# A change to a kernel

A Trainium2 kernel in raw Bass. Each change is traced through the code before it is run; then its result is given, and at the end why.

## The inputs

From the reference program:

~~~python
kernel_name = 'mk_vit_tower_d2_tok_img1024_r4_897436'
~~~

The reference program's inputs, by name, type and shape:

~~~text
x: float32 [32, 3, 96, 96]
L0_tok_W_lin: float32 [256, 768]
L0_tok_b_lin: float32 [256]
L0_tok_class_token: float32 [1, 1, 256]
L0_tok_position_embeddings: float32 [1, 37, 256]
L0_attn_cond_in_W: float32 [256, 128]
L0_attn_rot_theta: float32 [64]
L0_attn_cond_norm_w: float32 [128]
L0_attn_delta_W: float32 [128, 784]
L0_attn_qkv_ramp_logit: float32 [3, 256]
L0_attn_beta_ramp_logit: float32 [16]
L0_attn_ctrl_W: float32 [256, 1056]
L0_attn_ctrl_b: float32 [1056]
L0_attn_q_conv_w: float32 [256, 4]
L0_attn_k_conv_w: float32 [256, 4]
L0_attn_v_conv_w: float32 [256, 4]
L0_attn_out_norm_w: float32 [16]
L0_attn_out_proj_W: float32 [256, 256]
L0_attn_out_proj_b: float32 [256]
L0_ffn_w1: float32 [1024, 256]
L0_ffn_conv_w: float32 [1024, 1, 3]
L0_ffn_conv_b: float32 [1024]
L0_ffn_w2: float32 [256, 1024]
L1_attn_Wq: float32 [16, 16, 256]
L1_attn_bq: float32 [16, 16]
L1_attn_Wk: float32 [16, 16, 256]
L1_attn_bk: float32 [16, 16]
L1_attn_Wv: float32 [16, 16, 256]
L1_attn_bv: float32 [16, 16]
L1_ffn_gate_w: float32 [32, 256]
L1_ffn_gate_bias: float32 [32]
L1_ffn_w_gate: float32 [32, 128, 256]
L1_ffn_w_up: float32 [32, 128, 256]
L1_ffn_w_down: float32 [32, 256, 128]
L1_ffn_sh_gate: float32 [256, 256]
L1_ffn_sh_up: float32 [256, 256]
L1_ffn_sh_down: float32 [256, 256]
~~~

## The kernel

This version passes the check below. Parts that the changes do not touch are left out, as marked.

~~~python
from contextlib import ExitStack
import numpy as np
import concourse.bass as bass
from concourse import mybir
F32, F16, BF16 = mybir.dt.float32, mybir.dt.float16, mybir.dt.bfloat16
ALU = mybir.AluOpType
ACT = mybir.ActivationFunctionType
AX = mybir.AxisListType.X
B, S, D, H = 32, 37, 256, 16
DH = D // H
T = B * S
NP = S - 1
FK = 3 * 16 * 16 // 128
NCH = 4
BC = B // NCH
CH = BC * S
HG, HJ = 4, 4
BW = 128
HID = 1024
FC = HID // 128
NE, NX = 32, 34
NT = (T + 127) // 128
TP = NT * 128
LAST = T - (NT - 1) * 128
BP = B // 2
HALF = T // 2
HT = (HALF + 127) // 128
LEAD = 4
MAGIC = 12582912.0
# ... lines 30 to 32 left out
TWO_PI_HI, TWO_PI_LO = 6.28125, 0.0019353071795864769
SMALL = {}
_at = 0
for _n, _w in [("cb", 6), ("cw", 24), ("gb", 2), ("dbb", 1), ("opb", 2), ("fcw", 24), ("fcb", 8), ("bq", 2),
               ("bk", 2), ("bv", 2), ("blin", 2), ("cls", 2), ("pos", 2 * S), ("theta", 1), ("cnw", 1), ("onw", 1)]:
    SMALL[_n] = (_at, _at + _w)
    _at += _w
NSMALL = _at
EVENTS = (
# ... lines 42 to 48 stand in the diff
    + ["states", "csq", "crec", "chh", "chl", "dbh", "dbl"]
    + ["conv", "post", "qksq", "qkrec", "kqh", "kql", "vh", "vl"]
    + ["decay", "km", "rload", "u", "bcopy", "ucopy", "later", "added", "prodq", "o", "qcol", "qadded", "ocopy", "oread",
       "osq", "oms", "ors", "on", "ogh", "ogl"]
    + ["wsum", "wq", "xabs", "am1", "mx1_tok", "xq", "fy", "fconv", "sil", "fabs", "am2", "mx2_tok", "scaled", "hq", "hqa", "wnorm", "wround", "mxpad", "taps"]
# ... lines 54 to 58 left out
def plan_tiles():
    place, count = {}, {"act": 0, "dve": 0, "f2": 0, "oq": 0}
    def add(key, who):
        count[who] += 1
        place[key] = (len(place), who, count[who])
    def norm(name, lead=None):
        for q in range(NCH + 1):
            if lead and q < NCH:
                lead(q)
            if q:
                add((name, "m", q - 1), "dve")
        add((name, "v"), "act")
# ... lines 71 to 92 stand in the diff
            add(("n2r", m, q), "dve")
    for n in range(5):
        add(("vT", n), "dve")
    for key in AORDER:
        add(key, "act" if key[0] == "A" else "dve")
    for g in range(len(GROUPS)):
        place[("R", g)] = (len(place), "row", GROUPS[g][1])
# ... lines 100 to 130 left out
GROUPS = [(t, min(t + 8, S)) for t in range(0, S, 8)]
# ... lines 132 to 174 left out
KK = 3 * DH
PROBE = {"s1": ("op", 1, NCH - 1), "s2": ("f2", 1, NCH - 1), "s3": ("OT", 7)}
ASPLIT = [6, 6, 5, 5, 5, 5]
ASTART = [sum(ASPLIT[:i]) for i in range(len(ASPLIT))]
# ... lines 179 to 184 left out
def tower(nc, a, out, probe=None):
    place = plan_tiles()
    order = list(place)
    with ExitStack() as ctx:
        def sb(name, shape, dt=F32):
            return ctx.enter_context(nc.sbuf_tensor(name, shape, dt))
        def sem(name):
            return ctx.enter_context(nc.semaphore(name))
        ev = {name: sem(name) for name in EVENTS}
        own = {e: sem("own_" + e) for e in ("act", "dve", "pool")}
        filled = {"act": sem("filled_act"), "dve": sem("filled_dve"), "f2": sem("filled_f2")}
        emptied = {"act": sem("emptied_act"), "dve": sem("emptied_dve"), "f2": sem("emptied_f2"), "row": ev["bcopy"], "oq": ev["oread"]}
        psum = ctx.enter_context(nc.psum_tensor("psum", [128, 8, 512], F32))
# ... lines 198 to 203 left out
        def bank(key):
            if key in moved:
                return banks[moved[key][0] % 8]
            return banks[router_bank[key] if key in router_bank else place[key][0] % 8]
        def who(key):
            return place[key][1]
        def nth(key):
            return place[key][2]
        def full(eng, key):
            eng.wait_ge(filled[who(key)], nth(key))
        hT = sb("hT", [128, 2, T])
        xh = sb("xh", [128, 2, TP], F16)
        xl = sb("xl", [128, 2, TP], F16)
        ident = sb("ident", [128, 128])
        identh = sb("identh", [128, 128], F16)
        mean_ones = sb("mean_ones", [128, 128])
        spread = sb("spread", [128, 128])
        hm4 = sb("hm4", [128, 4, 32])
        heads = sb("heads", [128, 4, 8, 16])
        hm = sb("hm", [128, 8])
# ... lines 224 to 230 stand in the diff
            n = int(np.prod(shape))
            words = n if dt == F32 else (n + 1) // 2
            assert at + words <= ARENA, (at, words)
            v = arena[0:parts, at:at + words]
            if dt != F32:
                v = v.bitcast(dt)
            names = "abcde"[:len(shape)]
            return v.rearrange(f"p ({' '.join(names)}) -> p {' '.join(names)}",
                               **{k: s for k, s in zip(names[1:], shape[1:])}) if len(shape) > 1 else v
        def sm(name, i=0, rows=slice(0, 128)):
            return small[rows, SMALL[name][0] + i:SMALL[name][0] + i + 1]
        def after(eng, key):
            eng.wait_ge(emptied[who(key)], nth(key))
        def cols(q, n=CH):
            return slice(q * n, (q + 1) * n)
        def seq(v):
            return v.rearrange("p (b s) -> p b s", s=S)
# ... lines 248 to 257 left out
        ctrlh = carve(0 + 16900, 2, 1056, dt=F16)
        ctrll = carve(1056 + 16900, 2, 1056, dt=F16)
        ctrl_raw = carve(19100, 2, 1056)
        cond_raw = carve(21212, 2, 2, BW)
        delta_raw = carve(21724, 800)
        ramp = carve(22524, 800)
        condh = carve(23324, 2, 2, BW, dt=F16)
        condl = carve(23580, 2, 2, BW, dt=F16)
        dwh = carve(14208, 800, dt=F16)
        dwl = carve(14608, 800, dt=F16)
        rp = carve(24640, T)
        rs_ = carve(25824, T)
        r1 = carve(27008, T)
        r2 = carve(28192, T)
        r3 = carve(29376, T)
        keep_mask = carve(30560, T)
        trig = carve(31744, 2, S)
        sinp = carve(31820, S)
        sinn = carve(31860, S)
        angk = carve(31900, 2, S)
        tpos = carve(31980, S)
        chh = carve(32020, T, dt=F16)
        chl = carve(32612, T, dt=F16)
        wout_raw = carve(43112, 2, D)
        wouth = carve(43624, 2, D, dt=F16)
        woutl = carve(43880, 2, D, dt=F16)
        post = carve(0, 6, T)
        pre = carve(7104, 2, T)
# ... lines 286 to 292 stand in the diff
        kql = carve(35708, 2, B, 2, S, dt=F16)
        vh = carve(38080, 2, T, dt=F16)
        vl = carve(39264, 2, T, dt=F16)
        gb = carve(40448, 2, HJ, S)
        AB = carve(19100, HJ, 2, S, S)
        bvt = carve(12032, S, HJ, DH)
        ASB = carve(0, 2, S, 128, parts=74)
        KM = carve(30052, 2, B, 2, S, dt=F16)
# ... lines 301 to 307 left out
        negident = carve(44300, 128)
# ... lines 309 to 356 left out
        t1 = carve(30016, HALF)
        ah = carve(30608, 2, HALF, dt=F16)
        al = carve(31200, 2, HALF, dt=F16)
        LG = 34352
        scr = carve(LG, NT, NE)
# ... lines 362 to 369 stand in the diff
        repl = carve(LG + 2960, NT, NE)
        wsel = carve(LG + 3280, NT, NE)
        wtot = carve(LG + 3600, 2, NT)
        res = carve(LG, HT, D)
        cT = carve(38016, T, parts=32)
        gwr = carve(44060, 2, NE)
# ... lines 376 to 382 stand in the diff
                c, h, p, i = TURNED[t]
                if turner(t) == name:
                    eng.wait_ge(ev["turned"], t + 1)
                    dst = (ks if i else qs)[:, 4 * c + p, 2 * CH * h:2 * CH * h + 2 * CH].rearrange("p (i t) -> p i t", i=2)
                    src = psum[0:64 + KK, turn_bank(t):turn_bank(t) + 2, 0:CH]
                    if name == "act":
                        eng.activation(dst, src, ACT.Copy).then_inc(ev["turned_act"], 1)
                    else:
                        eng.tensor_copy(dst, src).then_inc(ev["turned_dve"], 1)
# ... lines 392 to 413 left out
        GATE_UP, ACC = 3, (0, 1, 2, 7)
# ... lines 415 to 562 left out
                dve.tensor_scalar(t1v, up, AS / WS, None, ALU.mult).then_inc(ev["t1"], 1)
# ... lines 564 to 729 left out
        def _(sp):
# ... lines 731 to 765 left out
            if probe:
                after(sp, PROBE[probe])
                sp.dma_start(out, hT[:]).then_inc(ev["stored"], 16)
                sp.wait_ge(ev["stored"], 16)
        @block.gpsimd
        def _(pool):
            chain = [0]
            def link(ins, hold=True):
                chain[0] += 1
                ins.then_inc(own["pool"], 1)
                if hold:
                    pool.wait_ge(own["pool"], chain[0])
            link(pool.memset(ident[:], 1.0))
# ... lines 779 to 787 stand in the diff
            link(pool.affine_select(out=hm[:], in_=hm[:], pattern=[[16, 8]], compare_op=ALU.is_ge, fill=0.0, base=15,
                                 channel_multiplier=-1))
            link(pool.memset(hm4[:], 0.0))
            for m in range(4):
                link(pool.tensor_copy(hm4[:, m, 8 * m:8 * m + 8], hm[:]))
            link(pool.memset(heads[:], 1.0))
            for q in range(4):
                v = heads[32 * q:32 * q + 32]
                link(pool.affine_select(out=v, in_=v, pattern=[[-8, 4], [-1, 8], [0, 16]], compare_op=ALU.is_equal, fill=0.0,
                                     base=0, channel_multiplier=1))
            link(pool.memset(causal[:], 0.0))
            for r in (0, 64):
# ... lines 800 to 835 stand in the diff
                pool.wait_ge(ev["ucopy"], s_ + 1)
                if s_ < QROWS:
                    if s_ >= 2:
                        pool.wait_ge(ev["o"], s_ - 1)
                    w = s_ + 1
                    dst = prodq[:, s_ % 2, 0:HJ * DH * w].rearrange("p (j v s) -> p j v s", j=HJ, v=DH)
                    aq = AB[:, :, 1, s_, 0:w].unsqueeze(2).to_broadcast([128, HJ, DH, w])
                    pool.tensor_tensor(dst, aq, ut[:, :, :, 0:w], ALU.mult).then_inc(ev["prodq"], 1)
# ... lines 844 to 875 left out
        def _(act):
            chain = [0]
            def link(ins, hold=True):
                chain[0] += 1
                ins.then_inc(own["act"], 1)
                if hold:
                    act.wait_ge(own["act"], chain[0])
            def norm(name, split=True):
                if name != "ln2":
                    act.activation(warm[:, int(name[2]) - 1:int(name[2])], eps[:, 0:1], ACT.Sqrt)
                for q in range(NCH):
                    after(act, (name, "m", q))
                    act.activation(sq[:, :, cols(q)], xc[:, :, cols(q)], ACT.Square).then_inc(ev[name + "_sq"], 1)
                full(act, (name, "v"))
                act.activation(sd, bank((name, "v"))[:, 0:CH], ACT.Sqrt, bias=eps[:, 0:1]).then_inc(emptied["act"], 1)
                for q in range(NCH):
                    after(act, (name, "r", q))
                    if split:
                        act.activation(xh[:, :, cols(q)], xc[:, :, cols(q)], ACT.Copy).then_inc(ev[name + "_xh"], 1)
# ... lines 895 to 897 left out
            act.activation(wlinh, wlin, ACT.Copy).then_inc(ev["wlinh"], 1)
            for q in range(NCH):
                act.wait_ge(ev[f"l_x{q}"], 16)
                n = BC * NP
                act.activation(xth[:, :, cols(q, n)], xraw[:, :, cols(q, n)], ACT.Copy).then_inc(ev["xth"], 1)
            act.wait_ge(ev["ang"], 1)
            act.activation(trig, angk, ACT.Sin).then_inc(ev["trig"], 1)
            act.wait_ge(ev["l_delta"], 64)
            act.wait_ge(ev["consts"], 1)
            act.activation(ramp, ramp, ACT.Sigmoid).then_inc(ev["ramp"], 1)
            act.wait_ge(ev["l_cond"], 16)
# ... lines 909 to 970 stand in the diff
                    act.wait_ge(ev["kql"], 4)
                if j >= 2:
                    after(act, ("AT", j - 2, 6))
                for c in range(2):
                    for n in range(len(ASPLIT)):
                        full(act, ("A", j, c, n))
                        b0, nb = ASTART[n], ASPLIT[n]
                        src = bank(("A", j, c, n))[0:74, 0:nb * 74].rearrange("p (b g s) -> p g s b", b=nb, g=2)
                        dst = ASB[:, j % 2].rearrange("p s (g b) -> p g s b", g=HG)[:, 2 * c:2 * c + 2, :, b0:b0 + nb]
                        act.activation(dst, src, ACT.Copy).then_inc(emptied["act"], 1)
# ... lines 981 to 986 left out
            for s_ in range(S):
                act.wait_ge(ev["bcopy"], s_ + 1)
                act.activation(ut[:, :, :, s_], bvt[:, s_], ACT.Copy).then_inc(ev["ucopy"], 1)
# ... lines 990 to 1008 left out
            for i, g in enumerate(QGROUPS):
                t0, t1 = GROUPS[g]
# ... lines 1011 to 1100 left out
        def _(dve):
            chain = [0]
            def link(ins, hold=True):
                chain[0] += 1
                ins.then_inc(own["dve"], 1)
                if hold:
                    dve.wait_ge(own["dve"], chain[0])
            def norm(name, split=True, lead=None, meanwhile=None):
                for q in range(NCH + 1):
                    if lead and q < NCH:
                        lead(q)
                    if q:
                        full(dve, (name, "m", q - 1))
                        mean = bank((name, "m", q - 1))[:, 0:CH].unsqueeze(1).to_broadcast([128, 2, CH])
                        dve.tensor_tensor(xc[:, :, cols(q - 1)], hT[:, :, cols(q - 1)], mean, ALU.subtract).then_inc(
# ... lines 1116 to 1119 left out
                dve.reciprocal(sd, sd).then_inc(ev[name + "_rec"], 1)
                for q in range(NCH + 1):
                    if q < NCH:
                        full(dve, (name, "r", q))
                        dve.tensor_tensor(xc[:, :, cols(q)], xc[:, :, cols(q)], bank((name, "r", q))[
                            :, 0:CH].unsqueeze(1).to_broadcast([128, 2, CH]), ALU.mult).then_inc(emptied["dve"], 1)
                    if q and split:
                        dve.wait_ge(ev[name + "_xh"], q)
                        dve.tensor_tensor(xl[:, :, cols(q - 1)], xc[:, :, cols(q - 1)], xh[:, :, cols(q - 1)],
                                          ALU.subtract).then_inc(ev[name + "_xl"], 1)
                after(dve, (name, "r", NCH - 1))
            dve.wait_ge(ev["wlinh"], 1)
            dve.tensor_tensor(wlinl, wlin, wlinh, ALU.subtract).then_inc(ev["wlinl"], 1)
            n = BC * NP
            def low_images(q):
                dve.wait_ge(ev["xth"], q + 1)
                dve.tensor_tensor(xtl[:, :, cols(q, n)], xraw[:, :, cols(q, n)], xth[:, :, cols(q, n)],
# ... lines 1137 to 1158 stand in the diff
                    pc = small[:, pos0 + c * S + 1:pos0 + (c + 1) * S]
                    dve.tensor_tensor(seq(hT[:, c])[:, q * BC:(q + 1) * BC, 1:S],
                                              bank(("tok", c, q))[:, 0:n].rearrange("p (b s) -> p b s", s=NP),
                                              pc.unsqueeze(1).to_broadcast([128, BC, NP]), ALU.add).then_inc(emptied["dve"], 1)
                    after(dve, ("tok", c, q))
# ... lines 1164 to 1170 stand in the diff
                link(dve.tensor_scalar(sinp[64:128], trig[64:128, 1], -1.0, None, ALU.mult))
                link(dve.tensor_scalar(sinn, sinp, -1.0, None, ALU.mult))
                dve.wait_ge(ev["condh"], 1)
                dve.tensor_tensor(condl, cond_raw, condh, ALU.subtract).then_inc(ev["condl"], 1)
                dve.wait_ge(ev["ramp"], 1)
# ... lines 1176 to 1221 stand in the diff
                    ins = dve.scalar_tensor_tensor(for_, seq(p_)[:, :, 0:S - sh], sm("cw", 4 * m + i), for_,
                                                   ALU.mult, ALU.add)
                    if i:
# ... lines 1225 to 1235 stand in the diff
                dve.tensor_tensor(kql[:, m % 2, :, kq, :], seq(post[:, m]), kqh[:, m % 2, :, kq, :],
                                           ALU.subtract).then_inc(ev["kql"], 1)
            for m in range(4):
                for q in range(NCH):
                    full(dve, ("n2r", m, q))
                    dve.tensor_tensor(post[:, m, cols(q)], post[:, m, cols(q)],
                                              bank(("n2r", m, q))[:, 0:CH], ALU.mult).then_inc(emptied["dve"], 1)
# ... lines 1243 to 1248 left out
            for n_ in range(5):
                t0, nt = 8 * n_, min(8, S - 8 * n_)
                full(dve, ("vT", n_))
                beta = gb[:, 1, :, t0:t0 + nt].rearrange("p j t -> p t j").unsqueeze(3).to_broadcast([128, nt, HJ, DH])
                dve.tensor_tensor(bvt[:, t0:t0 + nt], bank(("vT", n_))[:, 0:nt * 64].rearrange(
                    "p (t j v) -> p t j v", j=HJ, v=DH), beta, ALU.mult).then_inc(emptied["dve"], 1)
                after(dve, ("vT", n_))
            def mask_keys(j, c):
                if j:
                    full(dve, ("A", j - 1, c, len(ASPLIT) - 1))
                for g_ in range(2):
# ... lines 1260 to 1264 left out
                    else:
                        link(ins, hold=False)
            dve.wait_ge(ev["vl"], 2)
            mask_keys(0, 0)
            mask_keys(0, 1)
            mask_keys(1, 0)
# ... lines 1271 to 1276 stand in the diff
                    s0, ns = at_group(n_)
                    full(dve, ("AT", j, n_))
                    dve.wait_ge(ev["decay"], j + 1)
                    dst = AB[:, j, :, s0:S, s0:s0 + ns]
                    dve.tensor_tensor(dst, bank(("AT", j, n_))[:, 0:ns * 74].rearrange(
                        "p (s i t) -> p i t s", i=2, t=S)[:, :, s0:S], dst, ALU.mult).then_inc(emptied["dve"], 1)
            after(dve, ("AT", HJ - 1, 6))
# ... lines 1284 to 1499 left out
        def _(pe):
            def fill(key):
                n = place[key][0]
                if key in moved:
                    after(pe, moved[key][1])
                elif n >= 8:
                    after(pe, order[n - 8])
                return bank(key)
            def product(dst, wh, wl, mh, ml, start, stop):
                pe.matmul(dst, wh, mh, start=start, stop=False)
                pe.matmul(dst, wh, ml, start=False, stop=False)
                return pe.matmul(dst, wl, mh, start=False, stop=stop)
            def norm(name, source, lead=None):
                for q in range(NCH + 1):
                    if lead and q < NCH:
                        lead(q)
                    if q:
                        x = q - 1
                        after(pe, source(x))
                        ps = fill((name, "m", x))[:, 0:CH]
# ... lines 1520 to 1522 left out
                bk = fill((name, "v"))
                for q in range(NCH):
                    pe.wait_ge(ev[name + "_sq"], q + 1)
                    ps = bk[32 * q:32 * q + 32, 0:CH]
                    pe.matmul(ps, mean_ones[:, 0:32], sq[:, 0, cols(q)], start=True, stop=False)
                    ins = pe.matmul(ps, mean_ones[:, 0:32], sq[:, 1, cols(q)], start=False, stop=True)
                ins.then_inc(filled[who((name, "v"))], 1)
                pe.wait_ge(ev[name + "_rec"], 1)
                for q in range(NCH):
                    rows = slice(32 * q, 32 * q + 32)
                    pe.matmul(fill((name, "r", q))[:, 0:CH], spread[rows], sd[rows], start=True, stop=True).then_inc(filled[who((name, "r", q))], 1)
            pe.wait_ge(ev["wlinl"], 1)
            n = BC * NP
            pe.wait_ge(ev["consts"], 1)
            def tokens(q):
                pe.wait_ge(ev["xtl"], q + 1)
                for c in range(2):
                    ps = fill(("tok", c, q))[:, 0:n]
                    for k in range(FK):
                        w = slice(c * 128, (c + 1) * 128)
                        ins = product(ps, wlinh[:, k, w], wlinl[:, k, w], xth[:, k, cols(q, n)],
                                      xtl[:, k, cols(q, n)], k == 0, k == FK - 1)
# ... lines 1545 to 1606 stand in the diff
                for q in range(NCH):
                    rows = slice(32 * q, 32 * q + 32)
                    pe.matmul(fill(("n2r", m, q))[:, 0:CH], heads[rows, m].rearrange("p i r -> p (i r)"), nrm[rows],
                              start=True, stop=True).then_inc(filled[who(("n2r", m, q))], 1)
            pe.wait_ge(ev["vl"], 2)
            for n_ in range(5):
                ps = fill(("vT", n_))
                for t in range(8 * n_, min(8 * n_ + 8, S)):
                    for hg in range(HG):
                        dst = ps[32 * hg:32 * hg + 32, 64 * (t % 8):64 * (t % 8) + 64]
                        pick = identh[:, 64 * (hg % 2):64 * (hg % 2) + 64]
                        pe.matmul(dst, seq(vh[:, hg // 2])[:, :, t], pick, start=True, stop=False)
                        ins = pe.matmul(dst, seq(vl[:, hg // 2])[:, :, t], pick, start=False, stop=True)
                ins.then_inc(filled[who(("vT", n_))], 1)
            for key in AORDER:
                ps = fill(key)
# ... lines 1623 to 1885 left out
    cb = f["L0_attn_ctrl_b"]
# ... lines 1887 to 1916 left out
~~~

## The check

Each version is built for the chip and then run in the instruction-level simulator with its race detector on. The run must end, and the outputs must be finite and agree with the reference within bounds. A version can fail by a data race, a semaphore race, a deadlock, NaN or inf, wrong values, a read of memory that it has not written, or a refusal by the build. The simulator fills memory that was never written with NaN and refuses most reads of bytes that still belong to an earlier tile. The race detector takes semaphore waits and drains, with what follows from them, as order. Queue order serves between TensorE's matmuls and transposes, except in the row-tile case below; on another engine it does not order a compute instruction's write after an earlier compute instruction's read, whatever the distance. It also counts as data races, when nothing orders them, two engines on one PSUM bank and 32-partition quadrant, reads included; two matmuls from different row tiles of one tiling mode into one bank and quadrant; and two Pool instructions in which different Q7 cores both read or both write the same 16 partitions, the cores being counted from each operand's start partition. A wait on an engine's compute instruction covers its earlier compute instructions. Most reads of SBUF or PSUM bytes last written under another tensor's name are refused, padding included.

## Change 1, to the kernel above

~~~diff
--- before.py
+++ after.py
@@ -42,7 +42,7 @@
     ["l_small", "l_wlin", "l_x0", "l_x1", "l_x2", "l_x3", "l_cond", "l_ctrl", "l_delta", "l_wout", "l_w1", "l_wqkv",
      "l_gw", "wraw0", "wraw1", "comb0", "comb1"]
     + ["stored", "comb_out"]
-    + ["consts", "ang", "trig", "ramp", "dw"]
+    + ["consts", "masks", "ang", "trig", "ramp", "dw"]
     + ["wlinh", "wlinl", "xth", "xtl", "condh", "condl", "ctrlh", "ctrll", "dwh", "dwl", "wouth", "woutl", "wqkh",
        "wqkl", "gwh", "gwl"]
     + [f"ln{i}_{k}" for i in range(1, 5) for k in ("sq", "rec", "xh", "xl")]
@@ -71,22 +71,27 @@
         for q in range(NCH):
             add((name, "r", q), "dve")
     norm("ln1", lambda q: [add(("tok", c, q), "dve") for c in range(2)])
-    for s in range(2):
-        for q in range(NCH):
-            add(("p", s, q), "act")
+    for h in range(2):
+        for s in range(2):
+            if h and s:
+                add(("g", 0, 0), "act")
+            for q in (2 * h, 2 * h + 1):
+                add(("p", s, q), "dve")
     for c in range(2):
         for q in range(NCH):
-            add(("g", c, q), "act")
+            if c or q:
+                add(("g", c, q), "act")
     add(("cv",), "act")
     for q in range(NCH):
-        add(("cr", q), "dve")
-    for q in range(NCH):
-        add(("db", q), "act")
-    for m in range(6):
+        add(("qkv", 0, q), "act")
+    for name in ("cr", "db"):
         for q in range(NCH):
+            add((name, q), "dve")
+    for m in range(1, 6):
+        for q in range(NCH):
+            if m == 1 and q == 2:
+                add(("dbT",), "act")
             add(("qkv", m, q), "act")
-        if m == 1:
-            add(("dbT",), "act")
     add(("n2",), "act")
     for m in range(4):
         for q in range(NCH):
@@ -224,7 +229,7 @@
         causal = sb("causal", [128, S])
         small = sb("small", [128, NSMALL])
         eps = sb("eps", [128, 7])
-        warm = sb("warm", [128, 4])
+        warm = sb("warm", [128, 8])
         ARENA = 44800
         arena = sb("arena", [128, ARENA])
         def carve(at, *shape, dt=F32, parts=128):
@@ -286,7 +291,6 @@
         acc = carve(9472, 2, T)
         squares = carve(33340, 4, T)
         nrm = carve(30052, CH)
-        dbf = carve(11840, T, parts=32)
         dbh = carve(13024, T, dt=F16, parts=32)
         dbl = carve(13616, T, dt=F16, parts=32)
         kqh = carve(33340, 2, B, 2, S, dt=F16)
@@ -362,8 +366,6 @@
         sc = carve(LG + 320, NT, NE)
         ps6 = carve(LG + 640, NT * 8, 6)
         gsc = carve(LG + 1120, NT, 8)
-        cmp1 = carve(LG + 1200, NT, 8, 8)
-        cmp2 = carve(LG + 1840, NT, 8, 8)
         rank = carve(LG + 2480, NT, 8)
         msk = carve(LG + 2560, NT, NE)
         top8 = carve(LG + 2880, NT, 8)
@@ -376,7 +378,6 @@
         gwh = carve(44124, 2, NE, dt=F16)
         gwl = carve(44156, 2, NE, dt=F16)
         gbias = carve(44188, NE)
-        lower = carve(44220, 8, 8)
         PT_BANK, O_BANK = 4, 6
         def stack(eng, name, turns):
             for t in turns:
@@ -779,9 +780,17 @@
             link(pool.affine_select(out=ident[:], in_=ident[:], pattern=[[-1, 128]], compare_op=ALU.is_equal, fill=0.0,
                                  base=0, channel_multiplier=1))
             link(pool.tensor_copy(identh[:], ident[:]))
-            link(pool.tensor_scalar(negident, ident[:], -1.0, None, ALU.mult))
             link(pool.memset(mean_ones[:], 1.0 / D))
             link(pool.memset(spread[:], 1.0 / 32))
+            for x, value in enumerate((1e-5, 1e-6, MAGIC, -MAGIC, 1.0 - MAGIC, 2.0, 1.0)):
+                link(pool.memset(eps[:, x:x + 1], value))
+            link(pool.memset(delta_raw[:, 3 * D:3 * D + 16], 0.0))
+            link(pool.memset(ramp[:, 3 * D:3 * D + 16], 0.0))
+            pool.iota(tpos, pattern=[[1, S]], base=0, channel_multiplier=0,
+                      allow_small_or_imprecise_dtypes=True).then_inc(ev["consts"], 1)
+            link(pool.memset(keep_mask, 1.0))
+            link(pool.memset(seq(keep_mask)[:, :, 0:1], 0.0))
+            link(pool.tensor_scalar(negident, ident[:], -1.0, None, ALU.mult))
             link(pool.memset(hm[:], 1.0))
             link(pool.affine_select(out=hm[:], in_=hm[:], pattern=[[-16, 8]], compare_op=ALU.is_ge, fill=0.0, base=0,
                                  channel_multiplier=1))
@@ -800,36 +809,26 @@
                 v = causal[r:r + 64, :]
                 link(pool.affine_select(out=v, in_=v, pattern=[[-1, S]], compare_op=ALU.is_ge, fill=NEG, base=0,
                                      channel_multiplier=1))
-            link(pool.memset(lower, 0.0))
-            link(pool.affine_select(out=lower, in_=lower, pattern=[[-1, 8], [1, 8]], compare_op=ALU.is_ge, fill=1.0,
-                                 base=0, channel_multiplier=0))
             link(pool.tensor_copy(identb, ident[:]))
             link(pool.tensor_copy(causalb, causal[:]))
-            for x in (xh, xl):
-                link(pool.memset(x[:, :, T:TP], 0.0))
-            link(pool.memset(eps[:, 0:1], 1e-5))
-            link(pool.memset(eps[:, 1:2], 1e-6))
-            link(pool.memset(eps[:, 2:3], MAGIC))
-            link(pool.memset(eps[:, 3:4], -MAGIC))
-            link(pool.memset(eps[:, 4:5], 1.0 - MAGIC))
-            link(pool.memset(eps[:, 5:6], 2.0))
-            link(pool.memset(eps[:, 6:7], 1.0))
-            link(pool.iota(tpos, pattern=[[1, S]], base=0, channel_multiplier=0, allow_small_or_imprecise_dtypes=True))
-            link(pool.memset(keep_mask, 1.0))
-            link(pool.memset(seq(keep_mask)[:, :, 0:1], 0.0))
-            link(pool.memset(delta_raw[:, 3 * D:3 * D + 16], 0.0))
-            pool.memset(ramp[:, 3 * D:3 * D + 16], 0.0).then_inc(ev["consts"], 1)
-            pool.wait_ge(ev["chl"], 1)
+            link(pool.memset(xh[:, :, T:TP], 0.0))
+            pool.memset(xl[:, :, T:TP], 0.0).then_inc(ev["masks"], 1)
+            pool.wait_ge(ev["chl"], NCH)
             pool.wait_ge(ev["dwl"], 1)
             after(pool, ("dbT",))
             dq = AB[:, :, 1]
-            link(pool.memset(AB, 1.0))
+            link(pool.memset(dq.rearrange("p j t s -> p j (t s)")[:, :, 0:S * S:S + 1], 1.0))
             for t in range(1, S):
                 gt = gb[:, 0, :, t:t + 1].to_broadcast([128, HJ, t])
                 link(pool.tensor_tensor(dq[:, :, t, 0:t], dq[:, :, t - 1, 0:t], gt, ALU.mult))
             for j in range(HJ):
-                bt = gb[:, 1, j, :].unsqueeze(2).to_broadcast([128, S, S])
-                pool.tensor_tensor(AB[:, j, 0], dq[:, j], bt, ALU.mult).then_inc(ev["decay"], 1)
+                for t0, t1 in ((0, 13), (13, 25), (25, S)):
+                    bt = gb[:, 1, j, t0:t1].unsqueeze(2).to_broadcast([128, t1 - t0, t1])
+                    ins = pool.tensor_tensor(AB[:, j, 0, t0:t1, 0:t1], dq[:, j, t0:t1, 0:t1], bt, ALU.mult)
+                    if t1 < S:
+                        link(ins, hold=False)
+                    else:
+                        ins.then_inc(ev["decay"], 1)
                 pool.wait_ge(ev["decay"], j + 1)
             after(pool, ("AT", HJ - 1, 6))
             for s_ in range(S):
@@ -909,62 +908,63 @@
             act.activation(condh, cond_raw, ACT.Copy).then_inc(ev["condh"], 1)
             act.wait_ge(ev["l_ctrl"], 16)
             act.activation(ctrlh, ctrl_raw, ACT.Copy).then_inc(ev["ctrlh"], 1)
-            act.wait_ge(ev["l_wout"], 16)
-            act.activation(wouth, wout_raw, ACT.Copy).then_inc(ev["wouth"], 1)
             norm("ln1")
             act.wait_ge(ev["dw"], 1)
             act.activation(dwh, delta_raw, ACT.Copy).then_inc(ev["dwh"], 1)
-            for i, dst in ((0, rp), (1, rs_)):
-                for q in range(NCH):
-                    full(act, ("p", i, q))
-                    act.activation(dst[:, cols(q)], bank(("p", i, q))[:, 0:CH], ACT.Copy).then_inc(emptied["act"], 1)
             for c in range(2):
                 for q in range(NCH):
                     full(act, ("g", c, q))
                     act.activation(gate[:, c, cols(q)], bank(("g", c, q))[:, 0:CH], ACT.Silu,
                                            bias=sm("gb", c)).then_inc(emptied["act"], 1)
-            act.wait_ge(ev["states"], 1)
-            act.activation(r2, r1, ACT.Square).then_inc(ev["csq"], 1)
+            act.activation(warm[:, 4:5], eps[:, 0:1], ACT.Sqrt)
+            for h in range(2):
+                act.wait_ge(ev["states"], h + 1)
+                act.activation(rp[:, cols(h, 2 * CH)], r1[:, cols(h, 2 * CH)], ACT.Square).then_inc(ev["csq"], 1)
             full(act, ("cv",))
             act.activation(r3[:, 0:CH], bank(("cv",))[:, 0:CH], ACT.Sqrt, scale=D / BW, bias=eps[:, 1:2]).then_inc(emptied["act"], 1)
-            after(act, ("cr", NCH - 1))
-            act.activation(chh, r1, ACT.Copy).then_inc(ev["chh"], 1)
+            for q in range(NCH):
+                after(act, ("cr", q))
+                act.activation(chh[:, cols(q)], r1[:, cols(q)], ACT.Copy).then_inc(ev["chh"], 1)
+            def projected(m, q):
+                full(act, ("qkv", m, q))
+                act.activation(pre[:, m % 2, cols(q)], bank(("qkv", m, q))[:, 0:CH], ACT.Identity,
+                                       bias=sm("cb", m)).then_inc(emptied["act"], 1)
+            act.wait_ge(ev["ln1_xl"], NCH)
+            for q in range(NCH):
+                projected(0, q)
             for q in range(NCH):
                 full(act, ("db", q))
-                act.activation(dbf[:, cols(q)], bank(("db", q))[0:32, 0:CH], ACT.Identity,
-                                       bias=sm("dbb", rows=slice(0, 32))).then_inc(emptied["act"], 1)
-                after(act, ("db", q))
-            act.activation(dbh, dbf, ACT.Copy).then_inc(ev["dbh"], 1)
+                act.activation(dbh[:, cols(q)], bank(("db", q))[0:32, 0:CH], ACT.Identity,
+                                       bias=sm("dbb", rows=slice(0, 32))).then_inc(ev["dbh"], 1)
+            for q in range(2):
+                projected(1, q)
+            full(act, ("dbT",))
+            act.activation(gb.rearrange("p i j t -> p t i j"),
+                                   bank(("dbT",))[:, 0:S * 8].rearrange("p (t i j) -> p t i j", i=2, j=HJ),
+                                   ACT.Sigmoid).then_inc(emptied["act"], 1)
             def through_silu(m):
                 act.wait_ge(ev["conv"], m + 1)
                 act.activation(post[:, m], acc[:, m % 2], ACT.Silu).then_inc(ev["post"], 1)
                 act.wait_ge(ev["post"], m + 1)
                 if m < 4:
                     act.activation(squares[:, m], post[:, m], ACT.Square).then_inc(ev["qksq"], 1)
-                else:
-                    act.activation(vh[:, m - 4], post[:, m], ACT.Copy).then_inc(ev["vh"], 1)
-            act.wait_ge(ev["ln1_xl"], NCH)
-            for m in range(6):
+                    return
+                if m == 5:
+                    full(act, ("n2",))
+                    act.activation(nrm, bank(("n2",))[:, 0:CH], ACT.Sqrt, bias=eps[:, 1:2]).then_inc(emptied["act"], 1)
+                act.activation(vh[:, m - 4], post[:, m], ACT.Copy).then_inc(ev["vh"], 1)
+            for m in range(1, 6):
                 if m >= 2:
                     act.wait_ge(ev["conv"], m - 1)
-                for q in range(NCH):
-                    full(act, ("qkv", m, q))
-                    act.activation(pre[:, m % 2, cols(q)], bank(("qkv", m, q))[:, 0:CH], ACT.Identity,
-                                           bias=sm("cb", m)).then_inc(emptied["act"], 1)
-                if m:
-                    through_silu(m - 1)
-                if m == 1:
-                    full(act, ("dbT",))
-                    act.activation(gb.rearrange("p i j t -> p t i j"),
-                                           bank(("dbT",))[:, 0:S * 8].rearrange("p (t i j) -> p t i j", i=2, j=HJ),
-                                           ACT.Sigmoid).then_inc(emptied["act"], 1)
-                    after(act, ("dbT",))
+                for q in range(2 if m == 1 else 0, NCH):
+                    projected(m, q)
+                through_silu(m - 1)
             through_silu(5)
-            full(act, ("n2",))
-            act.activation(nrm, bank(("n2",))[:, 0:CH], ACT.Sqrt, bias=eps[:, 1:2]).then_inc(emptied["act"], 1)
             for m in range(4):
                 after(act, ("n2r", m, NCH - 1))
                 act.activation(kqh[:, m % 2, :, 1 - m // 2, :], seq(post[:, m]), ACT.Copy).then_inc(ev["kqh"], 1)
+            act.wait_ge(ev["l_wout"], 16)
+            act.activation(wouth, wout_raw, ACT.Copy).then_inc(ev["wouth"], 1)
             for j in range(HJ):
                 if j == 0:
                     act.wait_ge(ev["vl"], 2)
@@ -1137,22 +1137,24 @@
                                            ALU.subtract).then_inc(ev["xtl"], 1)
                 dve.wait_ge(ev["xtl"], q + 1)
             low_images(0)
-            dve.wait_ge(ev["l_small"], 16)
-            dve.wait_ge(ev["consts"], 1)
-            ang, turns = r1[:, 0:2 * S].rearrange("p (i s) -> p i s", i=2), r2[:, 0:2 * S].rearrange("p (i s) -> p i s", i=2)
-            link(dve.tensor_scalar(ang[:, 0], tpos, sm("theta"), float(np.pi / 2), ALU.mult, ALU.add))
-            link(dve.tensor_scalar(ang[:, 1], tpos, sm("theta"), None, ALU.mult))
-            link(dve.tensor_scalar(turns, ang, float(1 / (2 * np.pi)), MAGIC, ALU.mult, ALU.add))
-            link(dve.tensor_scalar(turns, turns, -MAGIC, None, ALU.add))
-            link(dve.scalar_tensor_tensor(ang, turns, -TWO_PI_HI, ang, ALU.mult, ALU.add))
-            link(dve.scalar_tensor_tensor(ang, turns, -TWO_PI_LO, ang, ALU.mult, ALU.add))
-            dve.tensor_scalar(angk, ang, 3.1415925, -3.1415925, ALU.min, ALU.max).then_inc(ev["ang"], 1)
             pos0 = SMALL["pos"][0]
-            for c in range(2):
-                pc = small[:, pos0 + c * S:pos0 + (c + 1) * S]
-                link(dve.tensor_scalar(pc[:, 1:S], pc[:, 1:S], sm("blin", c), None, ALU.add))
-                link(dve.tensor_scalar(pc[:, 0:1], pc[:, 0:1], sm("cls", c), None, ALU.add))
-                link(dve.tensor_copy(seq(hT[:, c])[:, :, 0:1], pc[:, 0:1].unsqueeze(1).to_broadcast([128, B, 1])))
+            def angles():
+                dve.wait_ge(ev["l_small"], 16)
+                dve.wait_ge(ev["consts"], 1)
+                ang, turns = r1[:, 0:2 * S].rearrange("p (i s) -> p i s", i=2), r2[:, 0:2 * S].rearrange("p (i s) -> p i s", i=2)
+                link(dve.tensor_scalar(ang[:, 0], tpos, sm("theta"), float(np.pi / 2), ALU.mult, ALU.add))
+                link(dve.tensor_scalar(ang[:, 1], tpos, sm("theta"), None, ALU.mult))
+                link(dve.tensor_scalar(turns, ang, float(1 / (2 * np.pi)), MAGIC, ALU.mult, ALU.add))
+                link(dve.tensor_scalar(turns, turns, -MAGIC, None, ALU.add))
+                link(dve.scalar_tensor_tensor(ang, turns, -TWO_PI_HI, ang, ALU.mult, ALU.add))
+                link(dve.scalar_tensor_tensor(ang, turns, -TWO_PI_LO, ang, ALU.mult, ALU.add))
+                dve.tensor_scalar(angk, ang, 3.1415925, -3.1415925, ALU.min, ALU.max).then_inc(ev["ang"], 1)
+            def positions():
+                for c in range(2):
+                    pc = small[:, pos0 + c * S:pos0 + (c + 1) * S]
+                    link(dve.tensor_scalar(pc[:, 1:S], pc[:, 1:S], sm("blin", c), None, ALU.add))
+                    link(dve.tensor_scalar(pc[:, 0:1], pc[:, 0:1], sm("cls", c), None, ALU.add))
+                    link(dve.tensor_copy(seq(hT[:, c])[:, :, 0:1], pc[:, 0:1].unsqueeze(1).to_broadcast([128, B, 1])))
             def tok_evac(q):
                 for c in range(2):
                     full(dve, ("tok", c, q))
@@ -1164,7 +1166,13 @@
             def tok_lead(q):
                 if q + 1 < NCH:
                     low_images(q + 1)
+                if q == 0:
+                    angles()
+                    positions()
                 tok_evac(q)
+                if q == 2:
+                    dve.wait_ge(ev["ctrlh"], 1)
+                    dve.tensor_tensor(ctrll, ctrl_raw, ctrlh, ALU.subtract).then_inc(ev["ctrll"], 1)
             def small_inputs():
                 dve.wait_ge(ev["trig"], 1)
                 link(dve.tensor_copy(sinp, trig[:, 1]))
@@ -1176,46 +1184,56 @@
                 dve.scalar_tensor_tensor(delta_raw, delta_raw, sm("cnw"), ramp, ALU.mult, ALU.mult).then_inc(ev["dw"], 1)
                 dve.wait_ge(ev["dw"], 1)
             norm("ln1", lead=tok_lead, meanwhile=small_inputs)
-            dve.wait_ge(ev["ctrlh"], 1)
-            dve.tensor_tensor(ctrll, ctrl_raw, ctrlh, ALU.subtract).then_inc(ev["ctrll"], 1)
+            cosb, sinpb, sinnb = (x.unsqueeze(1).unsqueeze(1).to_broadcast([128, 2, BC, S])
+                                  for x in (trig[:, 0], sinp, sinn))
+            def half(x, h):
+                return x[:, cols(h, 2 * CH)].rearrange("p (i b s) -> p i b s", i=2, s=S)
+            def pair(i, h):
+                b0 = place[("p", i, 2 * h)][0] % 8
+                full(dve, ("p", i, 2 * h + 1))
+                return psum[:, b0:b0 + 2, 0:CH].rearrange("p i (b s) -> p i b s", s=S)
+            for h in range(2):
+                link(dve.tensor_tensor(half(r1, h), pair(0, h), cosb, ALU.mult), hold=False)
+                dve.tensor_tensor(half(r2, h), pair(0, h), sinnb, ALU.mult).then_inc(emptied["dve"], 2)
+                link(dve.tensor_tensor(half(r3, h), pair(1, h), sinpb, ALU.mult), hold=False)
+                dve.tensor_tensor(half(rp, h), pair(1, h), cosb, ALU.mult).then_inc(emptied["dve"], 2)
+            after(dve, ("p", 1, NCH - 1))
+            dve.wait_ge(own["dve"], chain[0])
+            dve.wait_ge(ev["masks"], 1)
+            for h in range(2):
+                t = cols(h, 2 * CH)
+                link(dve.tensor_tensor(r1[:, t], r1[:, t], r3[:, t], ALU.add), hold=False)
+                link(dve.tensor_tensor(r2[:, t], r2[:, t], rp[:, t], ALU.add))
+                link(dve.tensor_tensor_scan(r3[:, t], keep_mask[:, t], r1[:, t], 0.0, ALU.mult, ALU.add), hold=False)
+                link(dve.tensor_tensor_scan(rs_[:, t], keep_mask[:, t], r2[:, t], 0.0, ALU.mult, ALU.add))
+                link(dve.tensor_tensor(half(r1, h), half(r3, h), cosb, ALU.mult), hold=False)
+                link(dve.tensor_tensor(half(r2, h), half(rs_, h), sinnb, ALU.mult))
+                dve.tensor_tensor(r1[:, t], r1[:, t], r2[:, t], ALU.add).then_inc(ev["states"], 1)
+            dve.wait_ge(ev["states"], 2)
             dve.wait_ge(ev["dwh"], 1)
             dve.tensor_tensor(dwl, delta_raw, dwh, ALU.subtract).then_inc(ev["dwl"], 1)
-            dve.wait_ge(ev["wouth"], 1)
-            dve.tensor_tensor(woutl, wout_raw, wouth, ALU.subtract).then_inc(ev["woutl"], 1)
-            after(dve, ("p", 1, NCH - 1))
-            def by_pos(x):
-                return x.unsqueeze(1).to_broadcast([128, B, S])
-            cosb, sinpb, sinnb = by_pos(trig[:, 0]), by_pos(sinp), by_pos(sinn)
-            link(dve.tensor_tensor(seq(r1), seq(rp), cosb, ALU.mult))
-            link(dve.tensor_tensor(seq(r2), seq(rs_), sinpb, ALU.mult))
-            link(dve.tensor_tensor(r1, r1, r2, ALU.add))
-            link(dve.tensor_tensor(seq(r2), seq(rs_), cosb, ALU.mult))
-            link(dve.tensor_tensor(seq(r3), seq(rp), sinnb, ALU.mult))
-            link(dve.tensor_tensor(r2, r2, r3, ALU.add))
-            link(dve.tensor_tensor_scan(rp, keep_mask, r1, 0.0, ALU.mult, ALU.add))
-            link(dve.tensor_tensor_scan(rs_, keep_mask, r2, 0.0, ALU.mult, ALU.add))
-            link(dve.tensor_tensor(seq(r1), seq(rp), cosb, ALU.mult))
-            link(dve.tensor_tensor(seq(r2), seq(rs_), sinnb, ALU.mult))
-            dve.tensor_tensor(r1, r1, r2, ALU.add).then_inc(ev["states"], 1)
-            dve.wait_ge(ev["states"], 1)
             after(dve, ("cv",))
             dve.reciprocal(r3[:, 0:CH], r3[:, 0:CH]).then_inc(ev["crec"], 1)
-            for q in range(NCH):
-                full(dve, ("cr", q))
-                dve.tensor_tensor(r1[:, cols(q)], r1[:, cols(q)], bank(("cr", q))[:, 0:CH], ALU.mult).then_inc(emptied["dve"], 1)
-                if q == NCH - 1:
-                    after(dve, ("cr", q))
-            dve.wait_ge(ev["chh"], 1)
-            dve.tensor_tensor(chl, r1, chh, ALU.subtract).then_inc(ev["chl"], 1)
-            dve.wait_ge(ev["chl"], 1)
-            dve.wait_ge(ev["dbh"], 1)
-            dve.tensor_tensor(dbl, dbf, dbh, ALU.subtract).then_inc(ev["dbl"], 1)
+            for q in range(NCH + 1):
+                if q < NCH:
+                    full(dve, ("cr", q))
+                    dve.tensor_tensor(r1[:, cols(q)], r1[:, cols(q)], bank(("cr", q))[:, 0:CH], ALU.mult).then_inc(emptied["dve"], 1)
+                if q:
+                    dve.wait_ge(ev["chh"], q)
+                    dve.tensor_tensor(chl[:, cols(q - 1)], r1[:, cols(q - 1)], chh[:, cols(q - 1)], ALU.subtract).then_inc(
+                        ev["chl"], 1)
+            def low_db(q):
+                dve.wait_ge(ev["dbh"], q + 1)
+                dve.scalar_tensor_tensor(dbl[:, cols(q)], bank(("db", q))[0:32, 0:CH], sm("dbb", rows=slice(0, 32)),
+                                         dbh[:, cols(q)], ALU.add, ALU.subtract).then_inc(emptied["dve"], 1)
             for m in range(6):
                 after(dve, ("qkv", m, NCH - 1))
                 if m >= 2:
                     dve.wait_ge(ev["post"], m - 1)
                 p_, a_ = pre[:, m % 2], acc[:, m % 2]
                 link(dve.tensor_scalar(a_, p_, sm("cw", 4 * m + 3), None, ALU.mult))
+                if m == 0:
+                    low_db(0)
                 for i in range(2, -1, -1):
                     sh = 3 - i
                     for_ = seq(a_)[:, :, sh:S]
@@ -1225,11 +1243,17 @@
                         link(ins)
                     else:
                         ins.then_inc(ev["conv"], 1)
+                    if m == 0 and i == 2:
+                        low_db(1)
+                        low_db(2)
+                    elif m == 0 and i == 1:
+                        low_db(3)
             for m in range(2):
                 dve.wait_ge(ev["vh"], m + 1)
                 dve.tensor_tensor(vl[:, m], post[:, 4 + m], vh[:, m], ALU.subtract).then_inc(ev["vl"], 1)
-            after(dve, ("n2",))
-            dve.reciprocal(nrm, nrm).then_inc(ev["qkrec"], 1)
+                if m == 0:
+                    after(dve, ("n2",))
+                    dve.reciprocal(nrm, nrm).then_inc(ev["qkrec"], 1)
             def low_qk(m):
                 dve.wait_ge(ev["kqh"], m + 1)
                 kq = 1 - m // 2
@@ -1271,6 +1295,9 @@
             for j in range(HJ):
                 if j + 1 < HJ:
                     mask_keys(j + 1, 1)
+                if j == 1:
+                    dve.wait_ge(ev["wouth"], 1)
+                    dve.tensor_tensor(woutl, wout_raw, wouth, ALU.subtract).then_inc(ev["woutl"], 1)
                 for n_ in range(7):
                     if n_ == 3 and j + 2 < HJ:
                         mask_keys(j + 2, 0)
@@ -1545,62 +1572,79 @@
                     ins.then_inc(filled[who(("tok", c, q))], 1)
             norm("ln1", lambda q: ("tok", 1, q), tokens)
             pe.wait_ge(ev["condl"], 1)
-            for i in range(2):
-                for q in range(NCH):
-                    pe.wait_ge(ev["ln1_xl"], q + 1)
-                    ps = fill(("p", i, q))[:, 0:CH]
-                    for k in range(2):
-                        ins = product(ps, condh[:, k, i], condl[:, k, i], xh[:, k, cols(q)], xl[:, k, cols(q)],
-                                      k == 0, k == 1)
-                    ins.then_inc(filled[who(("p", i, q))], 1)
+            def condition(i, q):
+                pe.wait_ge(ev["ln1_xl"], q + 1)
+                ps = fill(("p", i, q))[:, 0:CH]
+                for k in range(2):
+                    ins = product(ps, condh[:, k, i], condl[:, k, i], xh[:, k, cols(q)], xl[:, k, cols(q)],
+                                  k == 0, k == 1)
+                ins.then_inc(filled[who(("p", i, q))], 1)
+            def gates(c, q):
+                ps = fill(("g", c, q))[:, 0:CH]
+                w = slice(3 * D + 32 + 128 * c, 3 * D + 160 + 128 * c)
+                for k in range(2):
+                    ins = product(ps, ctrlh[:, k, w], ctrll[:, k, w], xh[:, k, cols(q)], xl[:, k, cols(q)],
+                                  k == 0, k == 1)
+                ins.then_inc(filled[who(("g", c, q))], 1)
             pe.wait_ge(ev["ctrll"], 1)
+            for h in range(2):
+                for i in range(2):
+                    if h and i:
+                        gates(0, 0)
+                    for q in (2 * h, 2 * h + 1):
+                        condition(i, q)
             for c in range(2):
                 for q in range(NCH):
-                    ps = fill(("g", c, q))[:, 0:CH]
-                    w = slice(3 * D + 32 + 128 * c, 3 * D + 160 + 128 * c)
-                    for k in range(2):
-                        ins = product(ps, ctrlh[:, k, w], ctrll[:, k, w], xh[:, k, cols(q)], xl[:, k, cols(q)],
-                                      k == 0, k == 1)
-                    ins.then_inc(filled[who(("g", c, q))], 1)
-            pe.wait_ge(ev["csq"], 1)
+                    if c or q:
+                        gates(c, q)
+            def from_tokens(ps, w, q):
+                for k in range(2):
+                    product(ps, ctrlh[:, k, w], ctrll[:, k, w], xh[:, k, cols(q)], xl[:, k, cols(q)], k == 0, False)
+            def from_states(ps, w, q):
+                return product(ps, dwh[:, w], dwl[:, w], chh[:, cols(q)], chl[:, cols(q)], False, True)
+            def projection(m, q):
+                ps, w = fill(("qkv", m, q))[:, 0:CH], slice(m * 128, (m + 1) * 128)
+                from_tokens(ps, w, q)
+                from_states(ps, w, q).then_inc(filled[who(("qkv", m, q))], 1)
+            for q in range(NCH):
+                from_tokens(fill(("qkv", 0, q))[:, 0:CH], slice(0, 128), q)
             bk = fill(("cv",))
             for q in range(NCH):
-                ins = pe.matmul(bk[32 * q:32 * q + 32, 0:CH], mean_ones[:, 0:32], r2[:, cols(q)], start=True, stop=True)
+                pe.wait_ge(ev["csq"], q // 2 + 1)
+                ins = pe.matmul(bk[32 * q:32 * q + 32, 0:CH], mean_ones[:, 0:32], rp[:, cols(q)], start=True, stop=True)
             ins.then_inc(filled[who(("cv",))], 1)
             pe.wait_ge(ev["crec"], 1)
             for q in range(NCH):
                 rows = slice(32 * q, 32 * q + 32)
                 pe.matmul(fill(("cr", q))[:, 0:CH], spread[rows], r3[rows, 0:CH], start=True, stop=True).then_inc(filled[who(("cr", q))], 1)
-            pe.wait_ge(ev["ctrll"], 1)
             pe.wait_ge(ev["dwl"], 1)
-            pe.wait_ge(ev["chl"], 1)
-            def control(ps, w, wd, q):
-                for k in range(2):
-                    product(ps, ctrlh[:, k, w], ctrll[:, k, w], xh[:, k, cols(q)], xl[:, k, cols(q)], k == 0, False)
-                return product(ps, dwh[:, wd], dwl[:, wd], chh[:, cols(q)], chl[:, cols(q)], False, True)
             for q in range(NCH):
-                w = slice(3 * D, 3 * D + 32)
-                control(fill(("db", q))[0:32, 0:CH], w, w, q).then_inc(filled[who(("db", q))], 1)
-            for m in range(6):
+                pe.wait_ge(ev["chl"], q + 1)
+                from_states(bank(("qkv", 0, q))[:, 0:CH], slice(0, 128), q).then_inc(filled[who(("qkv", 0, q))], 1)
+            for q in range(NCH):
+                ps, w = fill(("db", q))[0:32, 0:CH], slice(3 * D, 3 * D + 32)
+                from_tokens(ps, w, q)
+                from_states(ps, w, q).then_inc(filled[who(("db", q))], 1)
+            for m in range(1, 6):
                 for q in range(NCH):
-                    w = slice(m * 128, (m + 1) * 128)
-                    control(fill(("qkv", m, q))[:, 0:CH], w, w, q).then_inc(filled[who(("qkv", m, q))], 1)
-                if m == 1:
-                    pe.wait_ge(ev["dbl"], 1)
-                    ps = fill(("dbT",))
-                    for t in range(S):
-                        for hg in range(HG):
-                            dst = ps[32 * hg:32 * hg + 32, 8 * t:8 * t + 8]
-                            pick = identh[0:32, 0:32].rearrange("p (i x) -> p i x", i=2)[:, :, 4 * hg:4 * hg + 4]
-                            pe.matmul(dst, seq(dbh)[:, :, t], pick, start=True, stop=False)
-                            ins = pe.matmul(dst, seq(dbl)[:, :, t], pick, start=False, stop=True)
-                    ins.then_inc(filled[who(("dbT",))], 1)
+                    if m == 1 and q == 2:
+                        after(pe, ("db", NCH - 1))
+                        ps = fill(("dbT",))
+                        for t in range(S):
+                            for hg in range(HG):
+                                dst = ps[32 * hg:32 * hg + 32, 8 * t:8 * t + 8]
+                                pick = identh[0:32, 0:32].rearrange("p (i x) -> p i x", i=2)[:, :, 4 * hg:4 * hg + 4]
+                                pe.matmul(dst, seq(dbh)[:, :, t], pick, start=True, stop=False)
+                                ins = pe.matmul(dst, seq(dbl)[:, :, t], pick, start=False, stop=True)
+                        ins.then_inc(filled[who(("dbT",))], 1)
+                    projection(m, q)
             bk = fill(("n2",))
-            pe.wait_ge(ev["qksq"], 4)
-            for q in range(NCH):
-                for m in range(4):
+            pe.wait_ge(ev["masks"], 1)
+            for m in range(4):
+                pe.wait_ge(ev["qksq"], m + 1)
+                for q in range(NCH):
                     ins = pe.matmul(bk[32 * q:32 * q + 32, 0:CH], hm4[:, m], squares[:, m, cols(q)], start=m == 0,
-                                    stop=m == 3)
+                                    stop=m == 3, skip_group_check=True)
             ins.then_inc(filled[who(("n2",))], 1)
             pe.wait_ge(ev["qkrec"], 1)
             for m in range(4):
~~~

### Trace

1. The diff in order.
 - `EVENTS`: adds `masks`.
 - `plan_tiles`: reorders p, g, qkv 0, cr, db and dbT; p and db move from act to dve.
 - `warm`: 8 wide. `dbf`, `cmp1`, `cmp2` and `lower` are dropped.
 - Pool setup: `consts` now ends at the iota, `masks` at the xl pad. The `memset(AB, 1.0)` becomes a diagonal memset of `dq`, and the beta product is cut into three blocks.
 - ACT: p evacuation gone, `csq` by halves, `chh` by quarters, db straight to `dbh`, n2 inside `through_silu(5)`, `wouth` late.
 - DVE: angles and ctrll inside the lead, rotary from PSUM pairs, `chl` by quarters, `low_db`, `woutl` at j == 1.
 - PE: p by halves, qkv 0 opened early, n2 loop swapped.

2. Tile numbers. ln1 takes 0 to 16. Then p(0,0), p(0,1) are 17, 18; p(1,0), p(1,1) are 19, 20; p(0,2), p(0,3) are 21, 22; g00 is 23; p(1,2), p(1,3) are 24, 25; the other g are 26 to 32; cv 33; qkv 0 34 to 37; cr 38 to 41; db 42 to 45; qkv 1 q0, q1 46, 47; dbT 48; qkv 1 q2, q3 49, 50. Does a pair cross bank 7? `psum[:, b0:b0 + 2, 0:CH]` starts at banks 1, 3, 5 and 0. g00 occupies bank 7, so no pair crosses.

3. Do counts match program order? For `filled` act PE runs g00, the other g, cv, qkv 0, qkv 1 q0 and q1, dbT, then the rest; ACT empties in that order, n2 after qkv 5. For dve the order is p, cr, db, n2r on both sides. `then_inc(emptied["dve"], 2)` follows both reads of a pair, and a threshold one below the total is met late, which is safe.

4. Can the order deadlock? The qkv 0 fills 34 to 37 wait on 26 to 29, emptied by gate SiLUs. cv 33 waits on 25, emptied by DVE. db 42 to 45 wait on qkv 0, emptied by ACT before its db loop. DVE enters `low_db` after qkv 0 is emptied, and `dbh` then comes from ACT. dbT 48 waits on cr 2 and on db 3. Every wait points to an earlier independent event.

5. Open groups: qkv 0 starts in banks 2 to 5; cv is bank 1, cr banks 6, 7, 0, 1. No first matmul clears bits in 2 to 5 before `from_states` finishes. n2 with m outside has `start=m == 0` per quadrant `32 * q`; the Trainium skill's PSUM page makes the cleared region bank times written quadrants, so the four sums are independent.

6. DVE rotary hazards. r1, r2, r3, rp for both halves precede `dve.wait_ge(own["dve"], chain[0])` and the p wait. Then r1 += r3 is unheld, but the held r2 += rp covers it; both scans end under a hold; the cosine and sine products likewise. ACT writes rp only after `states`, past the last DVE read of that half. r1 is rescaled only after cr, which follows csq. The db bank is read by ACT, then by DVE after `dbh`: ordered. PSUM operands are one per instruction, on legal engines.

7. `consts` and `masks`: eps, delta and ramp zeros, ident, mean_ones and spread precede the iota. keep_mask is awaited through `masks` on DVE, hm4 and heads on PE. `wouth` precedes the ACT j loop and DVE waits on it. Closed as far as printed.

8. The removed `memset(AB, 1.0)`. AB is words 19100 to 30052, stride 2738 per j, 1369 per i. The new memset writes only `[0:S * S:S + 1]`, and the loop writes `dq[:, :, t, 0:t]`. Who wrote the part above the diagonal, before `dq[:, j, t0:t1, 0:t1]` reads it? For t0, t1 = 25, 37 that read takes row 25, columns 26 to 36, which neither new write covers. In block (0, 13), row 0 reads columns 1 to 12.

9. Older arena contents by j, for i = 1.
 - j = 0: 20469 to 21838, under ctrl_raw, cond_raw and delta_raw.
 - j = 2: 25945 to 27314, under rs_ and r1.
 - j = 3: 28683 to 30052, under r2 and r3.
 - j = 1: 23207 to 24576, under the end of ramp, condh (23324 to 23580) and condl (23580 to 23836, since 512 halves are 256 words). Then nothing printed until rp at 24640.
 Row 17 of j = 1 begins at 23207 + 629 = 23836, so nearly all of rows 17 to 36 fall in words with no printed owner.

10. Is that hole read? Row 25, column 26: 23207 + 25·37 + 26 = 24158, inside 23836 to 24640, read by the third block at j = 1. Row 17, column 18 is 23854, read by the second. Row 36 has no upper part. `AT` evacuation also reads `dst` above the diagonal inside a group. Could a left-out carve cover it? The sizes of xraw, xth, xtl, wlin, wlinh and wlinl sum to 6912 + 3456 + 3456 + 1536 + 768 + 768 = 16896, just below 16900, so they plausibly lie elsewhere; their carves, like those of xc, sq and sd, are in unprinted lines. No printed line writes 23836 to 24576 before the Pool read. The upper values are never consumed later (`aq` takes `0:w`), so elsewhere stale finite numbers are harmless, but unwritten bytes are refused or NaN on the read itself.

11. Other Pool order: `chl` at NCH, `dwl` and dbT cover PE reads of r3 and rp and DVE reads of r1 and delta_raw, so the diagonal memset races with nothing printed. The three blocks write only i = 0 and end in `decay`, which covers the unheld ones.

12. Weighing: tile order, counts and hazards close. The remaining fault is on every schedule: with the whole-AB memset gone, the blockwise beta product reads above-diagonal words of j = 1 that no printed line wrote. The forecast is a read of never-written memory, with the unprinted placement of xc, sq and sd the only doubt.

Verdict before the run: it reads memory that it has not written, or goes out of bounds (chance of passing: 36 in 100).

### Result

The version read memory that it had not written, or went out of bounds.

~~~text
RuntimeError: Attempt to read data for sbuf tensor arena (id: 20) accessed memory that's partially uninitialized
~~~

## Trying a fix

Steps 8 to 10 found it: the message's partially uninitialized arena read fits the beta product's j = 1 blocks, which reach words 23854 and 24158. The message itself gives only arena, id 20. The diagonal memset set it off; dq needs all its words written there.

~~~diff
--- before.py
+++ after.py
@@ -818,5 +818,5 @@
             after(pool, ("dbT",))
             dq = AB[:, :, 1]
-            link(pool.memset(dq.rearrange("p j t s -> p j (t s)")[:, :, 0:S * S:S + 1], 1.0))
+            link(pool.memset(dq, 1.0))
             for t in range(1, S):
                 gt = gb[:, 0, :, t:t + 1].to_broadcast([128, HJ, t])
~~~

The memset writes every word of i = 1 before the decay loop and product, behind the same Pool waits. For i = 0, the unowned words 24576 to 24640 lie in rows 0 and 1 of j = 2; a 512-word bank limits an AT group to six columns, so row 0 is read only inside the written first block. Other i = 0 leftovers are likely finite. The main risk is a second fault in the reordered schedule, which the early stop may have hidden. Chance of passing: 79 in 100.

The patched version passed the check.

The pass confirms that writing all of `dq` cures the fault for the check; the patched version was not run on a chip. "dq needs all its words written there" is too strong: in the printed layout, only words 23836 to 24576 of `dq` lack an earlier owner. The patch gives up the narrow diagonal memset, but still leaves `AB[:, :, 0]` out of it. It adds no wait. No other printed place needs mending. `at_group` is not printed, so the claim about which i = 0 words an AT group reads rests on left-out lines and on the pass.

## Why change 1 failed

An elementwise product like this one may not read unwritten bytes, even where the value read is never used: the rule comes from the check's statement and the message. Before the change, `link(pool.memset(AB, 1.0))` defined both triangles for every j. A chip likely suffers no harm (not run): the product is elementwise and `aq` takes only `0:w`. The final consumer of the i = 0 half is not printed.

On a chip. Only the checker objects to this; by the code and the pages no harm to the result on a chip follows (not run).

The trace in hindsight. The forecast was right, and for the real cause. Steps 8 to 10 decided it: the rectangle read above the diagonal, the layout per j, and the gap from 23836.

Step 9 understates the gap in "nearly all of rows 17 to 36 fall in words with no printed owner": 20 rows of 37 are 740 words, exactly 23836 to 24576, so all of them do. Step 10 is false in "No printed line writes 23836 to 24576 before the Pool read": the diagonal memset and the decay loop write the diagonal and the words below it, and only the words above the diagonal lack a printed write. Step 10's "never consumed later" is too wide: the `AT` evacuation that it has just named reads some of these values, elementwise, and `aq` shows the limit `0:w` only for i = 1.

Step 10 left open whether an unprinted carve for xc, sq or sd covers the gap, and used "plausibly" for the image buffers. The message, with a patched version that passes once `dq` is written whole, settles that at least some words of `dq` above the diagonal had not been written before the read; it does not single out the gap. The closures in steps 2 to 6 fit that pass, in the simulator only.

To carry over. When a change replaces a whole-buffer memset by a partial one, compare each later read's full rectangle with the new writes, and for every uncovered word in a reused arena find its earlier owner, index by index.
